# A change to a kernel

A Trainium2 kernel in raw Bass. Each change is traced through the code before it is run; then its result is given, and at the end why.

## The inputs

From the reference program:

~~~python
kernel_name = 'mk_gps_d2_gnn_r8_21a7ee'
~~~

The reference program's inputs, by name, type and shape:

~~~text
x: float32 [1250, 512]
src: int32 [20000]
dst: int32 [20000]
edge_attr_8: float32 [20000, 8]
L0_gnn_ln_g: float32 [512]
L0_gnn_ln_b: float32 [512]
L0_gnn_Wq: float32 [512, 512]
L0_gnn_bq: float32 [512]
L0_gnn_Wk: float32 [512, 512]
L0_gnn_bk: float32 [512]
L0_gnn_Wv: float32 [512, 512]
L0_gnn_bv: float32 [512]
L0_gnn_W1: float32 [512, 512]
L0_gnn_b1: float32 [512]
L0_gnn_W2: float32 [512, 512]
L0_gnn_b2: float32 [512]
L0_mix_Wqkv: float32 [1536, 512]
L0_mix_Wout: float32 [512, 512]
L0_mix_bout: float32 [512]
L0_ffn_Wg: float32 [512, 8]
L0_ffn_bg: float32 [8]
L0_ffn_W1: float32 [8, 512, 256]
L0_ffn_b1: float32 [8, 256]
L0_ffn_W2: float32 [8, 256, 512]
L0_ffn_b2: float32 [8, 512]
L1_gnn_W1l: float32 [512, 512]
L1_gnn_b1l: float32 [512]
L1_gnn_W1r: float32 [512, 512]
L1_gnn_W2l: float32 [512, 512]
L1_gnn_b2l: float32 [512]
L1_gnn_W2r: float32 [512, 512]
L1_gnn_ln1_w: float32 [512]
L1_gnn_ln1_b: float32 [512]
L1_gnn_ln2_w: float32 [512]
L1_gnn_ln2_b: float32 [512]
L1_mix_Wq: float32 [512, 512]
L1_mix_Wk: float32 [512, 512]
L1_mix_Wv: float32 [512, 512]
L1_mix_Wo: float32 [512, 512]
L1_mix_bo: float32 [512]
L1_mix_proj: float32 [266, 64]
L1_ffn_Wg: float32 [512, 16]
L1_ffn_bg: float32 [16]
L1_ffn_We: float32 [16, 512, 512]
L1_ffn_be: float32 [16, 512]
~~~

## The kernel

This version passes the check below. Parts that the changes do not touch are left out, as marked.

~~~python
from collections import namedtuple
from contextlib import ExitStack
import concourse.bass as bass
from concourse import mybir
import numpy as np
P = 128
N = 1250
D = 512
E = 20000
H = 8
HD = D // H
NT = 10
NP = NT * P
LAST = N - (NT - 1) * P
KC = D // P
GRP = [(0, 4), (4, 4), (8, 2)]
CH = [(0, 512), (512, 512), (1024, 256)]
# ... lines 18 to 25 left out
M = 266
# ... lines 27 to 62 left out
    return c, np.broadcast_to(np.arange(NP, dtype=np.float16), (P, NP)).copy()
class Build:
# ... lines 65 to 67 left out
    def over(self, name, new, shape, dt=F32, words=0):
        return self.nc.alloc_sbuf_tensor_at(f"s{self.stage}_{new}", shape, dt, offset=self.where[name] + 4 * words)
    def tools(self, ctx, sems):
        nc = self.nc
        self.stage = n = self.stage + 1
        def sb(name, shape, dt=F32):
            self.where[name] = -(-nc.sbuf_base // 32) * 32
            return ctx.enter_context(nc.sbuf_tensor(f"s{n}_{name}", shape, dt))
        ps = lambda name, shape, dt=F32: ctx.enter_context(nc.psum_tensor(f"s{n}_{name}", shape, dt))
# ... lines 77 to 84 left out
    def semaphore(self, name):
        self.held.append(self.nc.alloc_semaphore(name))
        return self.held[-1]
# ... lines 88 to 97 left out
    def take(self):
        n, k = self.n, len(self.banks)
        self.n += 1
        if n >= k:
            self.pe.wait_ge(self.free, n - k + 1)
        return self.banks[n % k]
    def done(self, ins):
        ins.then_inc(self.full, 1)
# ... lines 106 to 108 left out
    def take(self):
        self.n += 1
        self.eng.wait_ge(self.full, self.n)
        return self.banks[(self.n - 1) % len(self.banks)]
    def done(self, ins):
        ins.then_inc(self.free, 1)
    def all_done(self):
        self.eng.wait_ge(self.free, self.n)
def product(nc, dst, lhs, rhs, first=True, last=True):
    for i, (x, y) in enumerate(zip(lhs, rhs)):
        ins = nc.tensor.matmul(dst, x, y, start=first and i == 0, stop=last and i == len(lhs) - 1)
    return ins
def product3(nc, dst, lh, ll, rh, rl):
    return product(nc, dst, lh + ll + lh, rh + rh + rl)
def tile(x, t):
    return [x[:, c, t * P:(t + 1) * P] for c in range(x.shape[1])]
def chunks(w, c0=0, cw=D):
    return [w[:, c, c0:c0 + cw] for c in range(w.shape[1])]
def transposes(nc, fill, rows, ident, t0, nt, c):
    dst = fill.take()
    for t in range(nt):
        last = nc.tensor.transpose(dst[:, t * P:(t + 1) * P], rows[:, t0 + t, c * P:(c + 1) * P], ident)
# ... lines 131 to 176 left out
        return self.nc.scalar.activation(out, rows, ACT.Identity, scale=self.ln[:, n % 4, 2:3], bias=self.ln[:, n % 4, 3:4])
def row_chunks(w):
    return w.rearrange("(c p) n -> p c n", p=P)
def bcast(v, parts=P):
    return v.rearrange("(a n) -> a n", a=1).broadcast_to([parts, v.shape[0]])
def prepare(b, top):
# ... lines 183 to 192 left out
    b.xnT = psb("xnT", [P, KC, NP])
# ... lines 194 to 199 left out
    ident = cst[:, 0:128]
# ... lines 201 to 208 left out
    with ExitStack() as ctx:
        sb, ps, s = b.tools(ctx, "cst_in iota_in x_in ids_in ew_in gb_in zeroed stats roots root2 scaled xn tp tp_free onehot "
                                "chain_v counted offs_ps based pairs mm mm_free ids rec_ready pad_ready zero_in "
                                "pad_out kv_sb consts lnb")
        w_in = [b.semaphore(f"w_in{i}") for i in range(2)]
# ... lines 214 to 217 left out
        xn = xn_reg[:, :].rearrange("p (t d) -> p t d", t=NT)
# ... lines 219 to 233 left out
        before = sb("before", [EP, EP], BF16)
# ... lines 235 to 300 left out
            def take():
                n[0] += 1
                act.wait_ge(s.tp, n[0])
                return bank[(n[0] - 1) % 4]
# ... lines 305 to 442 left out
        def _(pe):
            n, m = [0], [0]
            def take():
                n[0] += 1
                if n[0] > 4:
                    pe.wait_ge(s.tp_free, n[0] - 4)
                return bank[(n[0] - 1) % 4]
            def fill():
# ... lines 451 to 508 left out
def linear_attention(b, top):
    nc, a, cst = b.nc, b.a, b.cst
    ident = cst[:, 0:128]
    with ExitStack() as ctx:
        sb, ps, s = b.tools(ctx, "fa fa_free fd fd_free kmax kexp qsub qexp qn v_in krow qT_in ctx_in cv ca "
                                "dst_oh dst_ps dst_sb deg_out deg_in degmax q_in")
        w_in = [b.semaphore(f"mw_in{i}") for i in range(3)]
        sb("w_reg", [P, 3 * KC * D])
# ... lines 517 to 567 left out
        def _(pe):
# ... lines 569 to 583 left out
            def rows(dst, wi, t, sem):
# ... lines 585 to 736 left out
def edge_scores(b, top):
# ... lines 738 to 747 left out
    b.mid = top.enter_context(ExitStack())
# ... lines 749 to 754 left out
    with ExitStack() as ctx:
        sb, ps, s = b.tools(ctx, "loaded loaded1 qh ql identb zeroed ids idsT dist away ohT qe prod red wv_in vs vs_free v_sb")
# ... lines 757 to 766 left out
        wv = b.over("AT", "wv", [P, KC, D], F32, KC * NP)
# ... lines 768 to 806 left out
        def _(act):
# ... lines 808 to 815 left out
            for j in range(NT):
                nc.scalar.activation(qh[:, j, :], q_rows[:, j, :], ACT.Copy).then_inc(s.qh, 1)
            act.wait_ge(s.zeroed, 1)
            for k, n in ((0, P), (1, TILES - P)):
                act.wait_ge(s.ids, k + 1)
                nc.scalar.activation(idsT[k][0:n, :], psD[k][0:n, 0:P], ACT.Copy).then_inc(s.idsT, 1)
# ... lines 822 to 824 left out
        def _(dve):
# ... lines 826 to 828 left out
            for j in range(NT):
                dve.wait_ge(s.qh, j + 1)
                nc.vector.tensor_tensor(ql[:, j, :], q_rows[:, j, :], qh[:, j, :], ALU.subtract).then_inc(s.ql, 1)
# ... lines 832 to 835 left out
            def values(k):
                dve.wait_ge(s.vs, k + 1)
                if k == 0:
                    dve.wait_ge(s.wv_in, 32)
# ... lines 840 to 863 left out
        def _(pe):
# ... lines 865 to 880 left out
            for v in range(QUADS):
# ... lines 882 to 884 left out
                for i in quad(v):
# ... lines 886 to 894 left out
                    if (t - V_FROM) % V_EVERY == 0 and 0 <= k <= NT:
                        if k == 0 and c == 0:
                            pe.wait_ge(s.wv_in, 32)
# ... lines 898 to 903 left out
def edge_softmax(b, top):
    nc, cst = b.nc, b.cst
    G = ST // 16
    with ExitStack() as ctx:
        sb, ps, s = b.tools(ctx, "c srep_s tpw tps evac ends sel selc carried squared minus back spread tb fin less fw fw_free row1")
# ... lines 909 to 913 left out
        T = sb("T", [P, G, P])
        M = [sb(f"M{q}", [P, G, P]) for q in range(2)]
# ... lines 916 to 926 left out
        ident = cst[:, 0:128]
# ... lines 928 to 936 left out
        def _(dve):
# ... lines 938 to 984 left out
            def subtract(n):
                g0, g1 = third(n)
                dve.wait_ge(s.fin, n + 1)
                v.tensor_tensor(by_group(g0, g1), Wg[:, g0:g1, :, :].rearrange("p g h t -> p t (g h)"),
                                bank[3 + n][:, 0:(g1 - g0) * P].rearrange("p (x t) -> p t x", t=16), ALU.subtract).then_inc(s.less, 1)
# ... lines 990 to 1035 left out
        def _(act):
            for which, dst in ((0, flat(Ft)), (1, Wt)):
                for n in range(3):
                    w = (min(4 * n + 4, G) - 4 * n) * P
                    act.wait_ge(s.tps, 3 * which + n + 1)
                    nc.scalar.activation(dst[:, 4 * n * P:4 * n * P + w], bank[3 * which + n][:, 0:w], ACT.Copy).then_inc(s.evac, 1)
# ... lines 1042 to 1047 left out
            nc.scalar.activation(Y[:, 2:4, :].rearrange("h q (t g) -> h q t g", t=16),
                                 bank[1][:H, 0:16 * 2 * G].rearrange("h (t q g) -> h q t g", t=16, q=2), ACT.Copy).then_inc(s.carried, 1)
            for q, e in ((0, 0), (1, P - 1)):
# ... lines 1051 to 1054 left out
                nc.scalar.activation(M[q][:, :, :], M[q][:, :, :], ACT.Copy, scale=-BIG).then_inc(s.minus, 1)
# ... lines 1056 to 1064 left out
def edge_sums(b, top):
    nc = b.nc
    with ExitStack() as ctx:
        sb, ps, s = b.tools(ctx, "zeroed made0 made1 oh0 oh1 used ready kept counts rounded stored split cv")
        VB = 8
        arrived = [b.semaphore(f"v_in{i}") for i in range(VB)]
# ... lines 1071 to 1080 left out
        acc = ps("acc", [P, 2, 4, D])
# ... lines 1082 to 1100 left out
        def _(dve):
            link = chain(dve, s.cv)
            nc.vector.memset(zeros[:, :], 0.0).then_inc(s.zeroed, 1)
            def split(k):
# ... lines 1105 to 1108 left out
                nc.vector.tensor_tensor(W3[:, part, 2 * H:3 * H], rest[:, part, :], W3[:, part, H:2 * H],
                                        ALU.subtract).then_inc(s.split, 1)
# ... lines 1111 to 1138 left out
        def _(act):
# ... lines 1140 to 1146 left out
            for j in range(NT):
# ... lines 1148 to 1156 left out
                for out, src in ((b.vals[:, j, :], pV), (b.den[:, j, :], pA[:, 2, 256:256 + 3 * H])):
                    nc.scalar.activation(out, src, ACT.Copy).then_inc(s.kept, 1)
                for k, (c0, cw) in enumerate(CH):
                    nc.scalar.activation(A32[j % 2][:, c0:c0 + cw], pA[:, k, 0:cw], ACT.Copy).then_inc(s.counts, 1)
# ... lines 1161 to 1165 left out
                nc.scalar.activation(b.AT[:, j, :], A32[j % 2][:, :], ACT.Copy).then_inc(s.rounded, 1)
            act.wait_ge(s.kept, 2 * NT)
            act.wait_ge(s.rounded, NT)
    b.mid.close()
# ... lines 1170 to 1175 left out
def block_in(nc, b, k, out, x_in):
    nc.gpsimd.indirect_dma_start(out=out, out_offset=None, in_=b.x_rows,
                                 in_offset=bass.IndirectOffsetOnAxis(ap=b.rows[:, k:k + 1], axis=0)).then_inc(x_in[k % 4], 16)
def attention_out(b, top):
    nc, a, cst = b.nc, b.a, b.cst
    ident = cst[:, 0:128]
# ... lines 1182 to 1184 left out
    b.rows = b.over("den", "rows", [P, BLOCKS], I32, 128)
    b.experts = b.over("den", "experts", [P, 4], I32, 160)
    b.b1 = psb("b1", [P, EXP0, HID0])
    b.x_rows = nc.dram_tensor("x_rows", (NP, D), F32).ap()
    b.wall_in = b.semaphore("wall_in")
    with ExitStack() as ctx:
        sb, ps, s = b.tools(ctx, "fa fa_free fd fd_free fv fv_half fv_free lg lg_free pf pf_free b_in listed routed g_in normed biased stats sd scaled xf cv cp "
                                "consts expd shifted sums hot inv rows stored kept w12h w12l woh wol wo_used mixh mixl vTl")
        EARLY = 4
        wo_in = [b.semaphore(f"wo_in{c}") for c in range(KC)]
        w12h, woh = (b.over("wall", n, [P, KC, D], F32R, (EARLY + i) * 4 * D) for i, n in enumerate(("w12h", "woh")))
# ... lines 1196 to 1201 stand in the diff
        b.wr = [b.over("b12", "wr_first", [P, D])[:, :]] + [wr_in[:, i, :] for i in range(3)]
        bias = b.over("wr_in", "bias", [P, 2, D])
        mixh, mixl = b.over("wr_in", "mixh", [P, KC, P], F32R, D), b.over("xnT", "mixl", [P, KC, NP], F32R)
        rden = b.over("wr_in", "rden", [P, NT, H], F32, 2 * D)
        wg, bg = sb("wg", [P, KC, EXP0]), sb("bg", [P, EXP0])
        place, both = sb("place", [P, EXP0]), sb("both", [P, NT, EXP0], BF16)
        lgs, top8, chosen = b.over("wr_in", "lgs", [P, NT, EXP0], F32, 2 * D + 80), sb("top8", [P, NT, 8]), sb("chosen", [P, 2])
        ix8, two, mp = sb("ix8", [P, 8], U32), b.over("wr_in", "two", [P, NT, 2, EXP0], F32, 2 * D + 160), sb("mp", [P, 2, EXP0])
# ... lines 1210 to 1213 left out
        lower, all1 = (b.over("wr_in", n, [P, P], BF16, o) for n, o in (("lower", 2 * D + 320), ("all1", 2 * D + 384)))
# ... lines 1215 to 1230 left out
        XB, YB = 4, 3
        x_in = [b.semaphore(f"x_in{i}") for i in range(XB)]
        y_out = [b.semaphore(f"y_out{i}") for i in range(YB)]
        over = lambda name, shape, words: b.over("xnT", name, shape, F32, words)
# ... lines 1235 to 1238 left out
        hT = [over(f"hT{i}", [P, 2, P], 7 * D + i * HID0) for i in range(2)]
# ... lines 1240 to 1248 left out
        def _(sp):
            sp.dma_start(bias[:, 0, :], bcast(a["L0_gnn_b2"])).then_inc(s.b_in, 16)
            sp.dma_start(bias[:, 1, :], bcast(a["L0_mix_bout"])).then_inc(s.b_in, 16)
# ... lines 1252 to 1259 left out
            for t in range(NT):
                if t == NT - 1:
                    sp.wait_ge(s.fd, NT)
                    for e in range(EARLY, EXP0):
                        expert_in(sp, b, e)
                sp.wait_ge(s.xf, t + 1)
                sp.dma_start(b.x_rows[t * P:(t + 1) * P, :], vals[:, t, :]).then_inc(s.kept if t < 6 else s.stored, 16)
            for k in range(BLOCKS):
                sp.wait_ge(z.ysb, k + 1)
                sp.dma_start(y_slots[k * P:(k + 1) * P, :], y[k % YB][:, :]).then_inc(y_out[k % YB], 16)
                if k == 2:
                    sp.wait_ge(s.routed, 1)
                    sp.dma_start(b.wl[:, :, :], row_chunks(a["L1_gnn_W1lT"])).then_inc(z.wl_in, 16)
                    for c in range(KC):
                        sp.dma_start(b.wr[c], a["L1_gnn_W1rT"][c * P:(c + 1) * P, :]).then_inc(z.wl_in, 16)
# ... lines 1275 to 1278 left out
        def _(pool):
            link = chain(pool, s.cp)
            pool.wait_ge(s.b_in, 32)
            link(nc.gpsimd.tensor_tensor(bias[:, 0, :], bias[:, 0, :], bias[:, 1, :], ALU.add))
            link(nc.gpsimd.tensor_tensor(bias[:, 0, :], bias[:, 0, :], b.b12[:, :], ALU.add))
            def mixed(t):
# ... lines 1285 to 1289 left out
                nc.gpsimd.tensor_tensor(mixl[:, :, t * P:(t + 1) * P], x, mixh[:, :, :], ALU.subtract).then_inc(s.mixl, 1)
# ... lines 1291 to 1299 left out
            pool.wait_ge(s.rows, 1)
# ... lines 1301 to 1306 left out
        def _(dve):
# ... lines 1308 to 1319 left out
            for c in range(KC):
                dve.wait_ge(s.w12h, c + 1)
                v.tensor_tensor(w12l[:, c, :], b.w12[:, c, :], w12h[:, c, :], ALU.subtract).then_inc(s.w12l, 1)
# ... lines 1323 to 1329 left out
            def low(t):
                src = turned_v.take()
                if t >= 2:
                    dve.wait_ge(s.fd, t - 1)
# ... lines 1334 to 1337 left out
            for c in range(KC):
                dve.wait_ge(s.woh, c + 1)
                v.tensor_tensor(wol[:, c, :], wo[:, c, :], woh[:, c, :], ALU.subtract).then_inc(s.wol, 1)
# ... lines 1341 to 1441 left out
            v.tensor_copy(b.rows[:, :], lgb[0][:, 0:BLOCKS]).then_inc(s.rows, 1)
# ... lines 1443 to 1446 left out
            v.tensor_tensor(lgs[:, :, :], lgs[:, :, :], top8[:, :, 0:1].broadcast_to([P, NT, EXP0]), ALU.subtract).then_inc(s.shifted, 1)
# ... lines 1448 to 1478 left out
        def _(act):
            turned_v = Emptier(act, bank[0:2], s.fv, s.fv_half)
            full = Emptier(act, bank[2:3], s.fa, s.fa_free)
            def high(t):
                src = turned_v.take()
                if t >= 2:
                    act.wait_ge(s.fd, t - 1)
                turned_v.done(nc.scalar.activation(vTh[t % 2][:, :, :], src[:, :].rearrange("p (c n) -> p c n", c=KC), ACT.Copy))
            for c in range(KC):
                nc.scalar.activation(w12h[:, c, :], b.w12[:, c, :], ACT.Copy).then_inc(s.w12h, 1)
            high(0)
            high(1)
            for c in range(KC):
                act.wait_ge(wo_in[c], 16)
                nc.scalar.activation(woh[:, c, :], wo[:, c, :], ACT.Copy).then_inc(s.woh, 1)
            for t in range(NT + 1):
                if t:
                    norm.apply(act, vals[:, t - 1, :], R0[:, t - 1, :], t - 1).then_inc(s.xf, 1)
# ... lines 1497 to 1506 left out
            def turned_x(k):
# ... lines 1508 to 1510 left out
                nc.scalar.activation(xT[k % 2][:, :, :], xTb[k % 2][:, :].rearrange("p (c n) -> p c n", c=KC), ACT.Copy).then_inc(z.xts, 1)
# ... lines 1512 to 1516 left out
            def turned_h(k):
# ... lines 1518 to 1520 left out
                nc.scalar.activation(hT[k % 2][:, :, :], hTb[k % 2][:, 0:HID0].rearrange("p (c n) -> p c n", c=2), ACT.Copy).then_inc(z.hts, 1)
# ... lines 1522 to 1531 left out
        def _(pe):
            fv = Filler(pe, bank[0:2], s.fv, s.fv_free)
            fa = Filler(pe, bank[2:3], s.fa, s.fa_free)
            fd = Filler(pe, bank[3:5], s.fd, s.fd_free)
            def turn(fill, t):
                dst = fill.take()
                for c in range(KC):
                    last = nc.tensor.transpose(dst[:, c * P:(c + 1) * P], vals[:, t, c * P:(c + 1) * P], ident)
                fill.done(last)
            def logits(t):
                pe.wait_ge(s.fa_free, t + 1)
                if t >= 2:
                    pe.wait_ge(s.lg_free, t - 1)
                product(nc, lgb[t % 2][:, 0:EXP0], tile(mixT, t), chunks(wg, 0, EXP0)).then_inc(s.lg, 1)
# ... lines 1546 to 1558 left out
            for t in range(NT + 2):
# ... lines 1560 to 1565 left out
                if t < NT:
                    dst = fd.take()
                    pe.wait_ge(s.mixl, t + 1)
                    xh, xl = chunks(mixh, 0, P), tile(mixl, t)
                    product(nc, dst[:, :], xh + xl + xh, chunks(woh) * 2 + chunks(wol), last=False).then_inc(s.wo_used, 1)
                    pe.wait_ge(s.fv_free, t + 1)
                    xh, xl = chunks(vTh[t % 2], 0, P), chunks(vTl[t % 2], 0, P)
# ... lines 1573 to 1576 left out
                if 1 <= t <= NT:
                    pe.wait_ge(s.xf, t)
# ... lines 1579 to 1596 left out
            def turn_x(k):
                pe.wait_ge(x_in[k % XB], 16 * (k // XB + 1))
# ... lines 1599 to 1613 left out
            def turn_h(k):
# ... lines 1615 to 1617 left out
                for m in range(2):
                    last = nc.tensor.transpose(hTb[k % 2][:, m * P:(m + 1) * P], h[k % 2][:, m * P:(m + 1) * P], ident)
                last.then_inc(z.ht, 1)
            def second(k):
# ... lines 1622 to 1624 left out
                for m in range(2):
                    last = nc.tensor.matmul(secb[k % 2][:, :], hT[k % 2][:, m, :],
# ... lines 1627 to 1637 left out
                if k + 2 < BLOCKS:
                    turn_x(k + 2)
                second(k)
            for r in regs:
                pe.free_register(r)
    b.route.close()
    b.fold.close()
def sage(b, top):
    nc, a, cst = b.nc, b.a, b.cst
# ... lines 1647 to 1659 stand in the diff
        R0, xn, xnT, AT = b.R0, b.vals, b.xnT, b.AT
        GB = 4
        g_in = [b.semaphore(f"g_in{i}") for i in range(GB)]
        yg = [h[:, 6 + i, :] for i in range(GB)]
        E3 = 3 * EXP0
        b2 = b.over("y_lo", "b2", [E3, D], F32, 6 * D)
        combT = b.over("y_lo", "combT", [E3, NP], F32R, 7 * D)
        comb3 = b.over("y_lo", "comb3", [P, NT, E3], F32R, 7 * D + NP)
        b2_hi, b2_parts = b.over("y_hi", "b2_hi", [E3, D], F32R, 8 * D), b.over("y_hi", "b2_parts", [E3, D], F32R, 9 * D)
        third = sb("third", [E3, 1])
        T = [P, KC, NP]
# ... lines 1671 to 1676 stand in the diff
        LEFT = NT * (H * VW - D)
        wkl = b.wkl = b.over("y_lo", "wkl", [P, KC, D], F32R, LEFT)
        b.where_xh, b.where_v32 = b.where["h"], b.where["y_hi"]
        b.where_wkl, b.where_wkh = b.where["y_lo"] + 4 * LEFT, b.where["y_lo"] + 4 * (LEFT + H * M)
        wkh = b.wkh = b.over("y_lo", "wkh", [P, KC, D], F32R, LEFT + H * M)
        A32 = b.over("AT", "A32", [P, NT, NP])
        VEC = (("L1_gnn_b1l", "L1_gnn_ln1_w", "L1_gnn_ln1_b"), ("L1_gnn_b2l", "L1_gnn_ln2_w", "L1_gnn_ln2_b"))
        block = ctx.enter_context(nc.Block())
        @block.sync
        def _(sp):
            for i in range(3):
                sp.dma_start(b2[i * EXP0:(i + 1) * EXP0, :], a["L0_ffn_b2"]).then_inc(s.b2_in, 16)
            few = sp.value_load(b.few[0:1, 0:1], min_val=0, max_val=1)
            with sp.If(few == 0):
                sp.dma_start(A32[:, :, :], b.AT_dram).then_inc(s.at_in, 16)
            for i in range(2):
                if i:
                    sp.wait_ge(s.z_in, NT)
                    sp.dma_start(wl[:, :, :], row_chunks(a["L1_gnn_W2lT"])).then_inc(s.w_in, 16)
                    for c in range(KC):
                        sp.dma_start(wr[c], a["L1_gnn_W2rT"][c * P:(c + 1) * P, :]).then_inc(s.w_in, 16)
                else:
                    sp.wait_ge(s.acc, 4)
                sp.dma_start(vec[:, 0, :], bcast(a[VEC[i][0]])).then_inc(s.b_in, 16)
                if i:
# ... lines 1702 to 1708 stand in the diff
        @block.tensor
        def _(pe):
            fa = Filler(pe, bank[:2], s.fa, s.fa_free)
            fy = Filler(pe, bank[2:4], s.fy, s.fy_free)
            fd = Filler(pe, bank[4:6], s.fd, s.fd_free)
            few = pe.value_load(b.few[0:1, 0:1], min_val=0, max_val=1)
            for n, (t0, nt) in enumerate(GRP):
                pe.wait_ge(s.c24, 3)
                if n == 2:
                    pe.wait_ge(s.cbs, 1)
                for t in range(nt):
                    last = nc.tensor.transpose(bank[6 + n % 2][:E3, t * P:(t + 1) * P], comb3[:, t0 + t, :].bitcast(F32), ident)
                last.then_inc(s.cbt, 1)
            pe.wait_ge(s.cbs, 3)
            pe.wait_ge(s.b_st, 1)
            def expert_bias(t):
                if t >= 2:
                    pe.wait_ge(s.bbs, t - 1)
# ... lines 1727 to 1757 stand in the diff
                        for t in range(NT):
# ... lines 1759 to 1764 stand in the diff
            for t in range(NT):
                dst = fv.take()
                fv.done(product3(nc, dst[:, :], tile(xh, t), tile(xl, t), chunks(wvh), chunks(wvl)))
        @block.scalar
        def _(act):
# ... lines 1770 to 1783 stand in the diff
            act.wait_ge(s.b2_in, 48)
            nc.scalar.activation(b2_hi[:, :], b2[:, :], ACT.Copy).then_inc(s.b_hi, 1)
            for n, (t0, nt) in enumerate(GRP):
                act.wait_ge(s.cbt, n + 1)
                nc.scalar.activation(combT[:, t0 * P:(t0 + nt) * P], bank[6 + n % 2][:E3, 0:nt * P], ACT.Copy).then_inc(s.cbs, 1)
            for t in range(NT + 2):
                if t < NT:
                    norm.root(act, t)
                    norm.apply(act, xn[:, t, :], R0[:, t, :], t).then_inc(s.xn, 1)
                    rows_in(0, t)
                if t >= 2:
# ... lines 1795 to 1816 stand in the diff
                fv.done(nc.scalar.activation(v32[:, t, :, 0:HD], src[:, :].rearrange("p (h d) -> p h d", h=H), ACT.Copy))
                if t == 1:
                    act.wait_ge(s.wk_in, 16)
                if t in (1, 2):
                    for c in range(2 * t - 2, 2 * t):
                        nc.scalar.activation(wkh[:, c, :], wk[:, c, :], ACT.Copy).then_inc(s.wkh, 1)
        @block.vector
        def _(dve):
            v = nc.vector
            link = chain(dve, s.cv)
            fy = Emptier(dve, bank[2:4], s.fy_half, s.fy_free)
            fd = Emptier(dve, bank[4:6], s.fd, s.fd_free)
            v.tensor_copy(comb3[:, :, 0:EXP0], b.comb[:, :, :]).then_inc(s.c24, 1)
            dve.wait_ge(s.c24, 1)
            v.tensor_tensor(comb3[:, :, EXP0:2 * EXP0], b.comb[:, :, :], comb3[:, :, 0:EXP0], ALU.subtract).then_inc(s.c24, 1)
            v.tensor_copy(comb3[:, :, 2 * EXP0:E3], comb3[:, :, 0:EXP0]).then_inc(s.c24, 1)
            link(v.tensor_scalar(third[:, :], cst[:E3, 603:604], 2.0 * EXP0, -1.0, ALU.is_ge, ALU.mult))
            link(v.tensor_scalar(rdeg[:, :], b.deg[:, :], 1.0, None, ALU.max))
            link(v.reciprocal(rdeg[:, :], rdeg[:, :]))
# ... lines 1836 to 1841 stand in the diff
                if t == 0:
                    dve.wait_ge(s.b_in, 16 * (layer + 1))
                src = fd.take()
                fd.done(v.tensor_tensor((h, xn)[layer][:, t, :], src[:, :], vec[:, 0, :], ALU.add))
                dve.wait_ge(s.fd_free, fd.n)
                dve.sem_inc(s.z_in, 1)
            def expert_sums(t):
                for k in range(2):
                    n = 2 * t + k
                    dve.wait_ge(g_in[n % GB], 16 * (n // GB + 1))
                    if k:
                        dve.wait_ge(s.acc, n)
                    v.scalar_tensor_tensor(out=R0[:, t, :], in0=yg[n % GB], scalar=b.best[:, t, k:k + 1], in1=R0[:, t, :],
                                           op0=ALU.mult, op1=ALU.add).then_inc(s.acc, 1)
                dve.wait_ge(s.acc, 2 * t + 2)
                dve.wait_ge(s.bb, t + 1)
                v.tensor_tensor(R0[:, t, :], R0[:, t, :], bank[6 + t % 2][:, :], ALU.add).then_inc(s.bbs, 1)
                dve.wait_ge(s.bbs, t + 1)
            for t in range(NT + 2):
                if t < NT:
                    expert_sums(t)
                    norm.stats(dve, link, R0[:, t, :], t)
                    norm.scales(dve, link, t)
                if t >= 2:
                    y_low_and_z(0, t - 2)
            for layer, out in ((0, h), (1, xn)):
# ... lines 1868 to 1873 stand in the diff
                        src = fd.take()
                        fd.done(v.scalar_tensor_tensor(out=out[:, t, :], in0=src[:, :], scalar=rdeg[:, t:t + 1], in1=out[:, t, :],
                                                       op0=ALU.mult, op1=ALU.add))
                        fd.all_done()
# ... lines 1878 to 1890 stand in the diff
                    if t >= 3 and layer == 0:
# ... lines 1892 to 1908 stand in the diff
                    if t < NT:
                        pool.wait_ge(s.hw, layer * NT + t + 1)
                        nc.gpsimd.tensor_tensor(out[:, t, :], out[:, t, :], vec[:, 2, :], ALU.add).then_inc(s.hb, 1)
                    if t:
                        u = t - 1
                        pool.wait_ge((s.h1, s.hb)[layer], layer * NT + u + 1)
# ... lines 1915 to 1920 stand in the diff
    EPS = 1e-4
    NORM = float(HD) ** -0.25
    VW = HD + 1
    with ExitStack() as ctx:
        sb, ps, s = b.tools(ctx, "w_in whs wls p_in p_zero ones_in bo biased cv "
                                "fs fs_free fk fk_free sqs sq_used dg_free qin "
                                "km km_free gm gx gx_free kbias ek ek_free ekb ctx_in ct ct_free kb_ps kb_in "
                                "dq dq_free kmx qbias rden scaled tq tq_free used oq_half oq_free fo fo_free o_in scr "
                                "g_in stats sd normed xf tr tr_free sums mean lgp idx sc ex gate gp xhi xlo weh wel be_in fe fe_free y out_s")
        T = [P, KC, NP]
        kf = b.over("AT", "kf", T, F32)
        wst = b.over("AT", "wst", [P, KC, D], F32, 2 * KC * NP)
# ... lines 1933 to 1935 left out
        sb("gap", [P, 8 * D - (H + 6) * M - 4])
        sb("xh_reg", [P, KC * NP])
        sb("v_reg", [P, NT * H * VW])
        xh, xl, v32 = b.xh, b.xl, b.v32
# ... lines 1940 to 1942 left out
        heads_of = lambda x, cw, i: x[:cw, 12 * i:12 * i + 12, :].rearrange("p (q b) d -> p q b d", b=3)[:, :, 0:3:2, :]
        placed = lambda x, cw, i, h: x[:cw, 12 * i + 3 * (h // 2) + h % 2:12 * i + 3 * (h // 2) + h % 2 + 2, :].rearrange("p b d -> p (b d)")
# ... lines 1945 to 1947 left out
        WH = [b.wkh, b.over("E0", "WqH", [P, KC, D], F32R), b.over("E1", "WoH", [P, KC, D], F32R)]
        WL = [b.wkl, b.over("E1", "WqL", [P, KC, D], F32R), b.over("cT", "WoL", [P, KC, D], F32R)]
# ... lines 1950 to 1957 left out
        bo = b.over("AT", "bo", [P, D], F32, 2 * KC * NP + KC * D)
        we_in = [b.semaphore(f"we_in{c}") for c in range(KC)]
        wg, bg, be = sb("wg", [P, KC, EXP1]), sb("bg", [1, EXP1]), sb("be", [P, D])
# ... lines 1961 to 1964 left out
        xf, xfT = b.over("AT", "xf", [P, NT, D]), b.over("AT", "xfT", T, F32, KC * NP)
# ... lines 1966 to 1974 left out
        def _(sp):
# ... lines 1976 to 1979 left out
            for i in range(2):
                if i:
                    sp.wait_ge(s.wls, i)
                sp.dma_start(wst[:, :, :], row_chunks(a[W[i]])).then_inc(s.w_in, 16)
# ... lines 1984 to 1999 left out
        def _(pool):
            g = nc.gpsimd
            g.memset(pj[:, :, :], 0.0).then_inc(s.p_zero, 1)
            def split(i):
                pool.wait_ge(s.w_in, 16 * (i + 1))
                g.tensor_copy(WH[i + 1][:, :, :], wst[:, :, :]).then_inc(s.whs, 1)
                pool.wait_ge(s.whs, i + 1)
                g.tensor_tensor(WL[i + 1][:, :, :], wst[:, :, :], WH[i + 1][:, :, :], ALU.subtract).then_inc(s.wls, 1)
# ... lines 2008 to 2027 left out
        def _(pe):
# ... lines 2029 to 2141 left out
            for t in range(NT + 2):
# ... lines 2143 to 2145 left out
                if t >= 2:
                    pe.wait_ge(s.xf, t - 1)
# ... lines 2148 to 2153 left out
            product(nc, bank[6][0:1, 0:EXP1], [mean[:, c:c + 1] for c in range(KC)], chunks(wg, 0, EXP1)).then_inc(s.lgp, 1)
# ... lines 2155 to 2158 left out
            for t in range(NT):
                dst = fe.take()
                cols = slice(t * P, (t + 1) * P)
                pe.wait_ge(s.xlo, t + 1)
# ... lines 2163 to 2169 left out
        def _(act):
            f = nc.scalar.activation
            fs = Emptier(act, bank[0:4], s.fs, s.fs_free)
            def transposed(nsq):
                for k in range(KC * len(CH)):
# ... lines 2175 to 2178 left out
                    f(sq[k % 2][:, 0:cw], src[:, 0:cw], ACT.Square, scale=NORM).then_inc(s.sqs, 1)
# ... lines 2180 to 2183 left out
            for r in range(2):
# ... lines 2185 to 2192 left out
                for h in range(4):
                    f(cT[:VW, 4 * r + h, :], bank[4 + h][:VW, 0:M], ACT.Copy).then_inc(s.ctx_in, 1)
# ... lines 2195 to 2205 left out
            for k in range(len(GH) + 3):
# ... lines 2207 to 2214 left out
                if k >= 3:
                    t0, nt, h = GH[k - 3]
                    if h % 2:
                        act.wait_ge(s.used, 2 * NT + k - 2)
                        f(xh[:, h // 2, t0 * P:(t0 + nt) * P], bank[6 + ((k - 3) // 2) % 2][:, 0:nt * P], ACT.Copy).then_inc(s.oq_half, 1)
# ... lines 2220 to 2227 left out
            for t in range(NT + 3):
                if t < NT:
                    norm.root(act, t)
                if 1 <= t <= NT:
                    norm.apply(act, xf[:, t - 1, :], R0[:, t - 1, :], t - 1).then_inc(s.xf, 1)
# ... lines 2233 to 2242 left out
            for t in range(NT):
                f(fh[:, :, t * P:(t + 1) * P], xfT[:, :, t * P:(t + 1) * P], ACT.Copy).then_inc(s.xhi, 1)
            act.wait_ge(s.sc, 1)
            f(sc[:, 2, :], sc[:, 1, :], ACT.Exp).then_inc(s.ex, 1)
            for c in range(KC):
                act.wait_ge(we_in[c], 16)
                f(weh[:, c, :], wes[:, c, :], ACT.Copy).then_inc(s.weh, 1)
        @block.vector
        def _(dve):
# ... lines 2252 to 2258 left out
            def half_norms(i):
                dve.wait_ge(s.sq_used, i * KC * len(CH))
# ... lines 2261 to 2279 left out
            v.tensor_scalar(kb[:, :, :], diag[:, 0, :, :], -1.0, g1[:, 1:2], ALU.mult, ALU.subtract).then_inc(s.kbias, 1)
# ... lines 2281 to 2291 left out
            for k in range(len(GH) + 3):
# ... lines 2293 to 2303 left out
                if k < len(GH):
                    t0, nt, h = GH[k]
                    for t in range(t0, t0 + nt):
# ... lines 2307 to 2310 left out
                        v.tensor_tensor(qb[:, t, h:h + 1], qmax[:, t, h:h + 1], diag[:, 1, t, h:h + 1], ALU.subtract).then_inc(s.qbias, 1)
# ... lines 2312 to 2387 left out
~~~

## The check

Each version is built for the chip and then run in the instruction-level simulator with its race detector on. The run must end, and the outputs must be finite and agree with the reference within bounds. A version can fail by a data race, a semaphore race, a deadlock, NaN or inf, wrong values, a read of memory that it has not written, or a refusal by the build. The simulator fills memory that was never written with NaN and refuses most reads of bytes that still belong to an earlier tile.

## Change 1, to the kernel above

~~~diff
--- before.py
+++ after.py
@@ -1196,6 +1196,7 @@
         wo, wol = (b.over("wall", n, [P, KC, D], dt, (EARLY + 2) * 4 * D) for n, dt in (("wo", F32), ("wol", F32R)))
         w12l = b.over("w12", "w12l", [P, KC, D], F32R)
         vTh, vTl = ([b.over("wall", f"{n}{i}", [P, KC, P], F32R, 7 * 4 * D + (2 * k + i) * D) for i in range(2)] for k, n in enumerate(("vTh", "vTl")))
+        sb("gap", [P, 112])
         sb("wr_in", [P, 3 * D])
         b.wl = b.over("w12", "wl", [P, KC, D])
         wr_in = b.over("wr_in", "wr_rest", [P, 3, D])
@@ -1647,13 +1648,20 @@
     ident = cst[:, 0:128]
     with ExitStack() as ctx:
         sb, ps, s = b.tools(ctx, "fa fa_free fy fy_half fy_free fd fd_free stats sd scaled xn z_in hn hw hb h1 cv  "
-                                "mid at_in w_in b_in lnv_in x3a wv_in wk_in xh xl wvh wvl wkh wkl fv fv_free b2_in c24 cbt cbs b_hi b_st bb bbs acc")
+                                "mid at_in w_in b_in lnv_in x3a wv_in wk_in whi wll wrl xf xlo x_out xh xl wvh wvl wkh wkl fv fv_free b2_in c24 cbt cbs b_hi b_st bb bbs acc")
         sb("w_reg", [P, 5 * D])
         wl, wr = b.wl, b.wr
         vec = sb("vec", [P, 3, D])
         h = sb("h", [P, NT, D])
         y_hi, y_lo = sb("y_hi", [P, NT, D], F32R), sb("y_lo", [P, NT, D], F32R)
-        hT = [sb(f"hT{i}", [P, KC, P]) for i in range(2)]
+        xhi = [sb(f"xhi{i}", [P, KC, P], F32R) for i in range(2)]
+        xlo = [b.over("xnT", f"xlo{i}", [P, KC, P], F32R, (8 + i) * D) for i in range(2)]
+        wlh, wrh = (b.over("xnT", n, [P, KC, D], F32R, k * KC * D) for k, n in enumerate(("wlh", "wrh")))
+        wll = b.over("w_reg", "wll", [P, KC, D], F32R)
+        wr_low = b.over("wr_in", "wr_low", [P, 3, D], F32R)
+        wrl = [b.over("w_reg", "wrl_first", [P, D], F32R, KC * D)[:, :]] + [wr_low[:, i, :] for i in range(3)]
+        x_in = [b.semaphore(f"xT_in{i}") for i in range(len(CH))]
+        xT_dram = nc.dram_tensor("xT_dram", (P, KC, NP), F32).ap()
         rdeg = sb("rdeg", [P, NT])
         norm = RowNorm(nc, sb, "n", s.stats, s.sd, s.scaled)
         bank = [ps(f"bank{i}", [P, D]) for i in range(8)]
@@ -1671,6 +1679,7 @@
         xh, xl = b.xh, b.xl = b.over("h", "xh", T, F32R), b.over("xnT", "xl", T, F32R)
         wv, wvl = b.over("w_reg", "wv", [P, KC, D]), b.over("w_reg", "wvl", [P, KC, D], F32R)
         wvh = sb("wvh", [P, KC, D], F32R)
+        xf = b.over("wvh", "xf", [P, KC, P])
         wk = b.over("AT", "wk", [P, KC, D], F32, 2 * KC * NP)
         VW = HD + 1
         v32 = b.v32 = b.over("y_hi", "v32", [P, NT, H, VW])
@@ -1702,7 +1711,15 @@
                     sp.wait_ge(s.h1, NT)
                 for j in (1, 2):
                     sp.dma_start(vec[:, j, :], bcast(a[VEC[i][j]])).then_inc(s.lnv_in, 16)
+                if i == 0:
+                    for t in range(NT):
+                        sp.wait_ge(s.xf, t + 1)
+                        sp.dma_start(xT_dram[:, :, t * P:(t + 1) * P], xf[:, :, :]).then_inc(s.x_out, 16)
+            sp.wait_ge(s.x_out, 16 * NT)
             sp.wait_ge(s.fd, 3 * NT)
+            sp.wait_ge(s.xlo, 2 * NT)
+            for i, (c0, cw) in enumerate(CH):
+                sp.dma_start(xnT[:, :, c0:c0 + cw], xT_dram[:, :, c0:c0 + cw]).then_inc(x_in[i], 16)
             sp.dma_start(wv[:, :, :], row_chunks(a["L1_mix_Wv"])).then_inc(s.wv_in, 16)
             sp.wait_ge(s.fd, 4 * NT)
             sp.dma_start(wk[:, :, :], row_chunks(a["L1_mix_Wk"])).then_inc(s.wk_in, 16)
@@ -1727,31 +1744,34 @@
                 nc.tensor.matmul(bank[6 + t % 2][:, :], combT[:, t * P:(t + 1) * P], b2_parts[:, :], start=True, stop=True).then_inc(s.bb, 1)
             expert_bias(0)
             expert_bias(1)
-            for layer, rows in ((0, xn), (1, h)):
-                for t in range(NT + 1):
-                    if layer and t == 1:
-                        pe.wait_ge(s.w_in, 16 * (KC + 1))
-                    if t:
-                        u = t - 1
-                        pe.wait_ge(s.fa_free, layer * NT + u + 1)
-                        x = tile(xnT, u) if layer == 0 else [hT[u % 2][:, c, :] for c in range(KC)]
-                        dst = fy.take()
-                        fy.done(product(nc, dst[:, :], x, chunks(wl)))
-                    if t < NT:
-                        pe.wait_ge((s.xn, s.h1)[layer], t + 1)
-                        dst = fa.take()
-                        for c in range(KC):
-                            last = nc.tensor.transpose(dst[:, c * P:(c + 1) * P], rows[:, t, c * P:(c + 1) * P], ident)
-                        fa.done(last)
-                        if layer == 0 and t + 2 < NT:
-                            expert_bias(t + 2)
-                    if t:
-                        dst = fd.take()
-                        fd.done(product(nc, dst[:, :], x, wr))
+            def turn(layer, t):
+                pe.wait_ge((s.xn, s.h1)[layer], t + 1)
+                dst = fa.take()
+                for c in range(KC):
+                    last = nc.tensor.transpose(dst[:, c * P:(c + 1) * P], (xn, h)[layer][:, t, c * P:(c + 1) * P], ident)
+                fa.done(last)
+                if layer == 0 and t + 2 < NT:
+                    expert_bias(t + 2)
+            def parts(fill, layer, t, high, low):
+                pe.wait_ge(s.fa_free, layer * NT + t + 1)
+                pe.wait_ge(s.xlo, layer * NT + t + 1)
+                dst = fill.take()
+                fill.done(product3(nc, dst[:, :], chunks(xhi[t % 2], 0, P), chunks(xlo[t % 2], 0, P), high, low))
+            turn(0, 0)
+            for layer in range(2):
+                for t in range(NT):
+                    if t and t + 1 < NT:
+                        turn(layer, t + 1)
+                    pe.wait_ge(s.wll, KC * (layer + 1))
+                    parts(fy, layer, t, chunks(wlh), chunks(wll))
+                    if t == 0 and layer == 0:
+                        turn(0, 1)
+                    pe.wait_ge(s.wrl, KC * (layer + 1))
+                    parts(fd, layer, t, chunks(wrh), wrl)
                 pe.wait_ge(s.fy_free, NT * (layer + 1))
-                n = fd.n
+                n, m = fd.n, fa.n
                 for yes, A, dt in ((1, AT, F32R), (0, A32, F32)):
-                    fd.n = n
+                    fd.n, fa.n = n, m
                     with pe.If(few == yes):
                         if not yes:
                             pe.wait_ge(s.at_in, 16)
@@ -1759,6 +1779,8 @@
                             dst = fd.take()
                             fd.done(product(nc, dst[:, :], [A[:, k, t * P:(t + 1) * P] for k in range(NT) for _ in range(2)],
                                             [y[:, k, :].bitcast(dt) for k in range(NT) for y in (y_hi, y_lo)]))
+                            if layer == 0 and t >= NT - 3 and t < NT - 1:
+                                turn(1, t - NT + 3)
             fv = Filler(pe, bank[6:8], s.fv, s.fv_free)
             pe.wait_ge(s.xl, len(CH))
             pe.wait_ge(s.wvl, KC)
@@ -1770,14 +1792,24 @@
             fa = Emptier(act, bank[:2], s.fa, s.fa_free)
             fy = Emptier(act, bank[2:4], s.fy, s.fy_half)
             def rows_in(layer, t):
+                n = layer * NT + t
                 src = fa.take()
-                if layer:
-                    if t >= 2:
-                        act.wait_ge(s.fd, NT * 2 + t - 1)
-                    out = hT[t % 2][:, :, :]
-                else:
-                    out = xnT[:, :, t * P:(t + 1) * P]
-                fa.done(nc.scalar.activation(out, src[:, :].rearrange("p (c n) -> p c n", c=KC), ACT.Copy))
+                if n:
+                    act.wait_ge(s.xlo, n)
+                    act.wait_ge(s.x_out, 16 * min(n, NT))
+                nc.scalar.activation(xf[:, :, :], src[:, :].rearrange("p (c n) -> p c n", c=KC), ACT.Copy).then_inc(s.xf, 1)
+                if t >= 2:
+                    act.wait_ge(s.fd, 2 * layer * NT + t - 1)
+                elif layer:
+                    act.wait_ge(s.fd, NT)
+                fa.done(nc.scalar.activation(xhi[t % 2][:, :, :], src[:, :].rearrange("p (c n) -> p c n", c=KC), ACT.Copy))
+            def w_high(c):
+                nc.scalar.activation(wlh[:, c, :] if c < KC else wrh[:, c - KC, :], wl[:, c, :] if c < KC else wr[c - KC], ACT.Copy
+                                     ).then_inc(s.whi, 1)
+            def x_high(c0, cw):
+                nc.scalar.activation(xh[:, :, c0:c0 + cw], xnT[:, :, c0:c0 + cw], ACT.Copy).then_inc(s.xh, 1)
+            for c in range(2 * KC):
+                w_high(c)
             def y_high(t):
                 src = fy.take()
                 fy.done(nc.scalar.activation(y_hi[:, t, :], src[:, :], ACT.Copy))
@@ -1795,22 +1827,31 @@
                     y_high(t - 2)
             for layer, rows in ((0, h), (1, xn)):
                 if layer:
-                    for t in range(NT + 1):
-                        if t < NT:
-                            rows_in(1, t)
-                        if t:
-                            y_high(t - 1)
+                    rows_in(1, 1)
+                    for t in range(NT):
+                        y_high(t)
+                        if t + 2 < NT:
+                            rows_in(1, t + 2)
                     act.wait_ge(s.mid, NT)
-                    for c0, cw in CH:
-                        nc.scalar.activation(xh[:, :, c0:c0 + cw], xnT[:, :, c0:c0 + cw], ACT.Copy).then_inc(s.xh, 1)
-                    act.wait_ge(s.wv_in, 16)
-                    for c in range(KC):
-                        nc.scalar.activation(wvh[:, c, :], wv[:, c, :], ACT.Copy).then_inc(s.wvh, 1)
+                    act.wait_ge(s.xlo, 2 * NT)
                 for t in range(NT + 1):
                     if t < NT:
                         norm.root(act, NT * (layer + 1) + t)
                     if t:
                         norm.apply(act, rows[:, t - 1, :], rows[:, t - 1, :], NT * (layer + 1) + t - 1).then_inc(s.hn, 1)
+                    if layer == 0 and 2 <= t < 2 + KC:
+                        act.wait_ge(s.w_in, 16 * (KC + 1))
+                        w_high(2 * t - 4)
+                        w_high(2 * t - 3)
+                    if layer == 0 and t == 8:
+                        rows_in(1, 0)
+                    if layer and 4 <= t < 4 + len(CH):
+                        act.wait_ge(x_in[t - 4], 16)
+                        x_high(*CH[t - 4])
+                    if layer and 7 <= t < 9:
+                        act.wait_ge(s.wv_in, 16)
+                        for c in range(2 * t - 14, 2 * t - 12):
+                            nc.scalar.activation(wvh[:, c, :], wv[:, c, :], ACT.Copy).then_inc(s.wvh, 1)
             fv = Emptier(act, bank[6:8], s.fv, s.fv_free)
             for t in range(NT):
                 src = fv.take()
@@ -1836,6 +1877,14 @@
             dve.wait_ge(s.b_hi, 1)
             v.scalar_tensor_tensor(out=b2_parts[:, :], in0=b2_hi[:, :], scalar=third[:, 0:1], in1=b2[:, :], op0=ALU.mult,
                                    op1=ALU.add).then_inc(s.b_st, 1)
+            for c in range(KC):
+                dve.wait_ge(s.whi, c + 1)
+                v.tensor_tensor(wll[:, c, :], wl[:, c, :], wlh[:, c, :], ALU.subtract).then_inc(s.wll, 1)
+            def x_low(t):
+                dve.wait_ge(s.fa_free, NT + t + 1)
+                if t >= 2:
+                    dve.wait_ge(s.fd, 2 * NT + t - 1)
+                v.tensor_tensor(xlo[t % 2][:, :, :], xf[:, :, :], xhi[t % 2][:, :, :], ALU.subtract).then_inc(s.xlo, 1)
             def y_low_and_z(layer, t):
                 src = fy.take()
                 fy.done(v.tensor_tensor(y_lo[:, t, :], src[:, :], y_hi[:, t, :], ALU.subtract))
@@ -1868,6 +1917,8 @@
                 if layer:
                     for t in range(NT):
                         y_low_and_z(1, t)
+                        if t + 2 < NT:
+                            x_low(t + 2)
                 dve.wait_ge(s.lnv_in, 32 * (layer + 1))
                 for t in range(NT + 3):
                     if t < NT:
@@ -1878,13 +1929,14 @@
                         norm.stats(dve, link, out[:, t, :], NT * (layer + 1) + t)
                     if 1 <= t <= NT:
                         norm.scales(dve, link, NT * (layer + 1) + t - 1)
-                    if layer and 1 <= t <= len(CH):
-                        c0, cw = CH[t - 1]
-                        dve.wait_ge(s.xh, t)
+                    if layer and 5 <= t < 5 + len(CH):
+                        c0, cw = CH[t - 5]
+                        dve.wait_ge(s.xh, t - 4)
                         v.tensor_tensor(xl[:, :, c0:c0 + cw], xnT[:, :, c0:c0 + cw], xh[:, :, c0:c0 + cw], ALU.subtract).then_inc(s.xl, 1)
-                    if layer and 4 <= t < 4 + KC:
-                        dve.wait_ge(s.wvh, t - 3)
-                        v.tensor_tensor(wvl[:, t - 4, :], wv[:, t - 4, :], wvh[:, t - 4, :], ALU.subtract).then_inc(s.wvl, 1)
+                    if layer and 8 <= t < 10:
+                        for c in range(2 * t - 16, 2 * t - 14):
+                            dve.wait_ge(s.wvh, c + 1)
+                            v.tensor_tensor(wvl[:, c, :], wv[:, c, :], wvh[:, c, :], ALU.subtract).then_inc(s.wvl, 1)
                     if 2 <= t <= NT + 1:
                         dve.wait_ge(s.hn, layer * NT + t - 1)
                         v.tensor_tensor(out[:, t - 2, :], out[:, t - 2, :], vec[:, 1, :], ALU.mult).then_inc(s.hw, 1)
@@ -1892,17 +1944,38 @@
                         dve.wait_ge(s.hb, t - 2)
                         v.scalar_tensor_tensor(out=h[:, t - 3, :], in0=h[:, t - 3, :], scalar=0.0, in1=xn[:, t - 3, :],
                                                op0=ALU.max, op1=ALU.add).then_inc(s.h1, 1)
+                    if layer == 0 and t in (9, 11):
+                        x_low((t - 9) // 2)
             for c in range(KC):
                 dve.wait_ge(s.wkh, c + 1)
                 v.tensor_tensor(wkl[:, c, :], wk[:, c, :], wkh[:, c, :], ALU.subtract).then_inc(s.wkl, 1)
         @block.gpsimd
         def _(pool):
+            def w_low(i, c):
+                n = 2 * KC * i + c
+                pool.wait_ge(s.whi, n + 1)
+                if c < KC:
+                    nc.gpsimd.tensor_tensor(wll[:, c, :], wl[:, c, :], wlh[:, c, :], ALU.subtract).then_inc(s.wll, 1)
+                else:
+                    nc.gpsimd.tensor_tensor(wrl[c - KC], wr[c - KC], wrh[:, c - KC, :], ALU.subtract).then_inc(s.wrl, 1)
+            def x_low(t):
+                pool.wait_ge(s.fa_free, t + 1)
+                if t >= 2:
+                    pool.wait_ge(s.fd, t - 1)
+                nc.gpsimd.tensor_tensor(xlo[t % 2][:, :, :], xf[:, :, :], xhi[t % 2][:, :, :], ALU.subtract).then_inc(s.xlo, 1)
             for n in range(2 * NT):
+                if n == GB:
+                    for c in range(KC, 2 * KC):
+                        w_low(0, c)
+                if n > GB and n % 2 == 0:
+                    x_low(n // 2 - 3)
                 if n >= GB:
                     pool.wait_ge(s.acc, n - GB + 1)
                 nc.gpsimd.indirect_dma_start(out=yg[n % GB], out_offset=None, in_=b.y_slots,
                                              in_offset=bass.IndirectOffsetOnAxis(ap=b.pos[:, n // 2, n % 2:n % 2 + 1], axis=0)
                                              ).then_inc(g_in[n % GB], 16)
+            for t in range(NT - 3, NT):
+                x_low(t)
             for layer, out in ((0, h), (1, xn)):
                 pool.wait_ge(s.lnv_in, 32 * (layer + 1))
                 for t in range(NT + 1):
@@ -1915,6 +1988,8 @@
                         if layer:
                             pool.wait_ge(s.mid, u + 1)
                         nc.gpsimd.tensor_tensor(R0[:, u, :], R0[:, u, :], out[:, u, :], ALU.add).then_inc((s.mid, s.x3a)[layer], 1)
+                    if layer == 0 and 2 <= t < 2 + 2 * KC:
+                        w_low(1, t - 2)
 def performer(b, top):
     nc, a, cst = b.nc, b.a, b.cst
     ident = cst[:, 0:128]
~~~

### Trace

1. Hunks in order.
 - attention_out: a 112-word tile `gap` goes in before `wr_in`.
 - sage declarations: new semaphores. `hT` becomes `xhi`. `wlh`, `wrh`, `xlo` lie over `xnT`; `wll`, `wrl`, `wr_low` lie over `w_reg` and `wr_in`. Three `x_in` and DRAM `xT_dram` are new, and `xf` lies over `wvh`.
 - sync: `xf` is stored to `xT_dram` ten times and later reloaded into `xnT` by `CH`.
 - tensor: `turn` and `parts` with `product3`; two layer-1 turns go inside both `pe.If` arms.
 - scalar: `rows_in` writes `xf` and `xhi`; `w_high` and `x_high` are spread over the norm loops.
 - vector: four `wll` subtractions, `x_low` for layer 1, `xl` and `wvl` later.
 - gpsimd: `w_low`, and `x_low` for layer 0.

2. Space over `xnT`. It has KC*NP = 5120 words = 10D. `wlh` takes 0..4D, `wrh` 4D..8D, `xlo` 8D..10D. An exact fit, with no overlap.

3. Does `wll` destroy `wl`? `w_reg` is 5D and was allocated but not written until `wv`. `wl` (4D, over `w12`) plus `wr_first` (D, over `b12`) is also 5D, so `w_reg` reads as the reservation for them. `wll` at 0 and `wrl_first` at KC*D = 4D then give in-place subtractions, the form `w12l` over `w12` already has. The allocations of `w12` and `b12` are left out. `wr_low` is at the same base as `wr_rest`, also in place.

4. Does `xf` (first D words of the 4D `wvh`) meet `wr_in` (3D)? D + 3D = 4D, and the 112-word gap moves `wr_in` by 448 bytes, consistent with placing it behind `xf`. The exact addresses depend on omitted allocations. Inside attention_out the tiles over `wr_in` move with it; the highest printed one is `all1` at 2D+384, 64 words long, below 3D.

5. Weights, layer 0. ACT issues `w_high` 0..7, so `whi` = 1..8. DVE waits `c + 1` for c = 0..3 and raises `wll` to 4. Pool runs c = 4..7 at n = 4, waits 5..8 and raises `wrl` to 4. PE waits 4 and 4. The matmuls before the change read `wl` in layer 0 with no wait in this block, so the load's wait belongs to attention_out.

6. Start of layer 0, tried for a cycle. PE: `turn(0,0)` needs `xn` 1. ACT `rows_in(0,0)` has n = 0 and waits only for the bank; `fa_free` = 1. PE `parts(fy,0,0)` needs `xlo` 1, which Pool gives at n = 6, after `acc` 1 and 2 (n = 4, 5) from `expert_sums(0)`. That needs gathers 0, 1 and `bb` 1, from the opening `expert_bias(0)`. Then `turn(0,1)`: `xn` 2, and `bbs` 2 for `expert_bias(3)`. ACT `rows_in(0,1)` waits `xlo` 1 and `x_out` 16. SP reaches that store after `acc` 4, from `expert_sums(1)` with gathers 2, 3, already issued. No cycle.

7. Middle trip, t = 5. ACT `rows_in(0,5)` needs `turn(0,5)`, issued in PE trip 4 after `parts(fd,0,3)`. That needs `xlo` 4, Pool's `x_low(3)` at n = 12; before it n = 11 waits `acc` 8, given by `expert_sums(3)`. DVE `expert_sums(5)` needs gathers 10, 11, after `x_low(2)` at n = 10, whose `fa_free` is 3. `bb` 6 comes from `expert_bias(5)` in `turn(0,3)`. Closes.
 Last trips: n = 18 gives `x_low(6)`, and the tail gives 7, 8, 9, so `xlo` = 10.

8. Single-buffered `xf`. A rewrite waits `xlo` n (last reader) and `x_out` 16*min(n, NT) (last store). Store t waits `xf` t+1, so one store is in flight and `x_out` is not met by mixed increments, the hazard the Trainium skill's DMA page warns of.
 `x_low` waits `fa_free`, carried by the second ACTIVATE, and not `xf`. Could the first be unfinished? The Trainium skill's PSUM page gives ScalarE's queue as strict FIFO, and both ACTIVATEs read the same bank. That page speaks of the queue rather than of each write, so a small doubt stays.

9. `xhi` and `xlo` reuse. For t >= 2 the writers wait `fd` t-1; `parts(fd,0,t-2)` raises exactly that, and its `fy` matmuls come earlier on PE, whose matmuls complete in program order. In layer 1, t = 0, 1 wait `fd` 10; t = 2 waits 21, which is `parts(fd,1,0)` after ten sums.

10. Reload of `wl`, `wr`. SP waits `z_in` 10, after every layer-0 product. `w_in` reaches 16*5 = 80, and ACT waits 80 before `w_high` at t = 2..5 (c = 0..7, `whi` 9..16). Pool waits 9..16 at its t = 2..9. Pool's `hb` at t = 3 comes after `w_low(1,0)`, which needs ACT's t = 2 only. `w_in` depends on nothing in that loop. `wll` 8 and `wrl` 8 follow; the change of `wll` from DVE to Pool is ordered through `z_in`.

11. Turns within the sums. Both arms restore `fa.n` to 10 and make two turns, so either arm ends with 12 and `fd.n` 20. `turn(1,0)` at t = 7 needs `h1` 1, from DVE t = 3; `turn(1,1)` at t = 8 needs `h1` 2, from DVE t = 4. Sums 7 and 8 need DVE only to trips 5 and 6. ACT `rows_in(1,0)` at t = 8 needs `fa` 11, `xlo` 10, `x_out` 160. DVE `x_low(0)` at t = 9 needs `fa_free` 11, after ACT's t = 8, whose `scales(7)` is at DVE t = 8. `x_low(1)` at t = 11 needs `rows_in(1,1)`, behind ACT's t = 10, whose `scales(9)` is at DVE t = 10. No cycle.

12. Layer 1. PE t = 1..8 turns 2..9; with the two early ones, ten. ACT: `y_high(t)`, then `rows_in(1,t+2)`, waiting `xlo` 10+t+2, from `x_low(t+1)`, which DVE issues after `y_low_and_z(1,t-1)`. `fd` 20+t+1 is `parts(fd,1,t)`. Closes for t = 0 and t = 7.

13. Restoring `xnT`. SP waits `x_out` 160, `fd` 30, `xlo` 20. By `fd` 30 every matmul on `wlh`, `wrh`, `xlo` is done, and PE had waited for the subtractions that read them. ACT waits `x_in[0..2]` at t = 4..6; DVE waits `xh` 1..3 at t = 5..7. `xh` over `h`: ACT has waited `mid` 10 and has emptied all ten layer-1 turns. `wvh` over `xf` and `wr_low` waits `wv_in`, issued after those same waits. `wvh` c = 0,1 then 2,3 at t = 7, 8; DVE takes them at t = 8, 9. Complete before `s.xl` 3 and `wvl` 4 on PE.

14. Other overlays. `y_high(8)` over `b2_hi` follows `parts(fy,0,8)`, issued after `expert_bias(9)` in `turn(0,7)`. `y_lo` 7 follows DVE's own wait for `bb` 10. Operands: Pool subtractions use SBUF only and write F32R, as for `mixl`; all six matmul parts are F32R.

15. Weighing. No cycle, unordered access or miscounted semaphore was found. The riskiest new access is the reload of `xnT` over the weight halves, closed by `sp.wait_ge(s.fd, 3 * NT)` and `sp.wait_ge(s.xlo, 2 * NT)`. Residual risk lies in the left-out addresses behind `gap`, `w_reg` and `wr_in`, and in the FIFO argument for `xf`. The forecast is a pass.

Verdict before the run: it passes the check (chance of passing: 75 in 100).

### Result

The version passed the check. It also gave the right result on a Trainium2 chip.

## Why change 1 passed

A near version failed with a semaphore race:

~~~text
SemaphoreRace: Activation (I-24976) waits for semaphore $131 x_in_14 >= 16, which can be met by SP (I-22882) (incremented it to 16) and also by SP (I-22884) (incremented it to 48): on hardware the wait may pass after either.
~~~

From that version to this one:

~~~diff
--- before.py
+++ after.py
@@ -1649,5 +1649,5 @@
     with ExitStack() as ctx:
         sb, ps, s = b.tools(ctx, "fa fa_free fy fy_half fy_free fd fd_free stats sd scaled xn z_in hn hw hb h1 cv  "
-                                "mid at_in w_in b_in lnv_in x3a wv_in wk_in whi wll wrl xf xlo x_out x_in xh xl wvh wvl wkh wkl fv fv_free b2_in c24 cbt cbs b_hi b_st bb bbs acc")
+                                "mid at_in w_in b_in lnv_in x3a wv_in wk_in whi wll wrl xf xlo x_out xh xl wvh wvl wkh wkl fv fv_free b2_in c24 cbt cbs b_hi b_st bb bbs acc")
         sb("w_reg", [P, 5 * D])
         wl, wr = b.wl, b.wr
@@ -1661,4 +1661,5 @@
         wr_low = b.over("wr_in", "wr_low", [P, 3, D], F32R)
         wrl = [b.over("w_reg", "wrl_first", [P, D], F32R, KC * D)[:, :]] + [wr_low[:, i, :] for i in range(3)]
+        x_in = [b.semaphore(f"xT_in{i}") for i in range(len(CH))]
         xT_dram = nc.dram_tensor("xT_dram", (P, KC, NP), F32).ap()
         rdeg = sb("rdeg", [P, NT])
@@ -1718,6 +1719,6 @@
             sp.wait_ge(s.fd, 3 * NT)
             sp.wait_ge(s.xlo, 2 * NT)
-            for c0, cw in CH:
-                sp.dma_start(xnT[:, :, c0:c0 + cw], xT_dram[:, :, c0:c0 + cw]).then_inc(s.x_in, 16)
+            for i, (c0, cw) in enumerate(CH):
+                sp.dma_start(xnT[:, :, c0:c0 + cw], xT_dram[:, :, c0:c0 + cw]).then_inc(x_in[i], 16)
             sp.dma_start(wv[:, :, :], row_chunks(a["L1_mix_Wv"])).then_inc(s.wv_in, 16)
             sp.wait_ge(s.fd, 4 * NT)
@@ -1846,5 +1847,5 @@
                         rows_in(1, 0)
                     if layer and 4 <= t < 4 + len(CH):
-                        act.wait_ge(s.x_in, 16 * (t - 3))
+                        act.wait_ge(x_in[t - 4], 16)
                         x_high(*CH[t - 4])
                     if layer and 7 <= t < 9:
@@ -1967,6 +1968,6 @@
                     for c in range(KC, 2 * KC):
                         w_low(0, c)
-                if n >= GB and n % 2 == 0:
-                    x_low(n // 2 - 2)
+                if n > GB and n % 2 == 0:
+                    x_low(n // 2 - 3)
                 if n >= GB:
                     pool.wait_ge(s.acc, n - GB + 1)
@@ -1974,6 +1975,6 @@
                                              in_offset=bass.IndirectOffsetOnAxis(ap=b.pos[:, n // 2, n % 2:n % 2 + 1], axis=0)
                                              ).then_inc(g_in[n % GB], 16)
-            x_low(NT - 2)
-            x_low(NT - 1)
+            for t in range(NT - 3, NT):
+                x_low(t)
             for layer, out in ((0, h), (1, xn)):
                 pool.wait_ge(s.lnv_in, 32 * (layer + 1))
~~~

Rule: where a wait asks for only part of what the loads in flight will add, only the loads it counts may be able to meet it; three loads in flight on one semaphore, waited for at 16, 32 and 48, break that. (`b2_in` also takes three loads at once, but its printed wait asks for the full 48.) The message reports it, and the Trainium skill's DMA page says why: each load's engines finish independently, so "wait sem ≥ 16·(k+1)" can pass before load k has fully landed.

The easiest break was the reload of `xnT`. SP issues one load per entry of `CH`, with no wait between them. In the near version all three did `.then_inc(s.x_in, 16)` and ACT waited `s.x_in` at 16, 32 and 48. The message shows the wait for 16 met by SP I-22882 (to 16) or I-22884 (to 48), likely the first and third loads. `x_high(*CH[0])` could then have read stale columns.

This version makes `x_in` a list of three semaphores, increments with `.then_inc(x_in[i], 16)` and waits with `act.wait_ge(x_in[t - 4], 16)`. Each receives one increment of 16, so 16 means that chunk has landed. The diff also moves Pool's `x_low` calls of layer 0: t = 0 to 6 come two gathers later and t = 7 goes into the tail; the message does not concern those lines.

`x_out` may stay shared: store t waits `s.xf` t+1, and `rows_in` rewrites `xf` only after `act.wait_ge(s.x_out, 16 * min(n, NT))`, so one store is in flight. Before the reload, `fd` 30 and `xlo` 20 retire the weight and `xlo` overlays.

The trace in hindsight. Step 13 decided the reload: it paired `x_in[0..2]` with ACT's t = 4..6, and with `fd` 30 and `xlo` 20. It did not say that separate semaphores are what keeps those waits sound; step 8 tested the shared-semaphore hazard only for `x_out`, and step 15 closed the reload on `fd` and `xlo` alone.

Step 4 is false at "the highest printed one is `all1`": `all1` ends at word 1472, while `wr_rest`, `[P, 3, D]`, ends at 1536, exactly the 3D size.

Steps 3 and 4 rested on left-out allocations, and step 5 guessed where the wait for `wl` stands. The result shows that none of those, nor the `xf` doubt of step 8, hid a fault in this check, though it does not show the left-out lines; the chip run gave right values.

To carry over. When a change reloads a buffer by several DMAs issued without waits between them and consumes it chunk by chunk, check that each load in flight has its own semaphore; share one only where each increment that a wait does not count is ordered after that wait or after the increments it counts, as with a single DMA in flight, or where the wait asks for the full count of all of them.
